# A change to a kernel

A Trainium2 kernel in raw Bass. Each change is traced through the code before it is run; then its result is given, and at the end why.

## The inputs

From the reference program:

~~~python
kernel_name = 'mk_seq_postln_d1_jaxref_r4_b46bf4'
~~~

The reference program's inputs, by name, type and shape:

~~~text
L0_attn_x: float32 [2, 2048, 256]
L0_attn_w_qkv: float32 [768, 256]
L0_attn_w_o: float32 [256, 256]
L0_attn_ln1_g: float32 [256]
L0_attn_ln1_b: float32 [256]
L0_attn_ln2_g: float32 [256]
L0_attn_ln2_b: float32 [256]
L0_attn_mlp_w1: float32 [1024, 256]
L0_attn_mlp_b1: float32 [1024]
L0_attn_mlp_w2: float32 [256, 1024]
L0_attn_mlp_b2: float32 [256]
L0_ffn_wqkv: float32 [2, 256, 1536]
L0_ffn_q_scale: float32 [2, 64]
L0_ffn_k_scale: float32 [2, 64]
L0_ffn_wo: float32 [2, 512, 256]
L0_ffn_ln_g: float32 [2, 256]
L0_ffn_ln_b: float32 [2, 256]
L0_ffn_w1: float32 [2, 256, 1364]
L0_ffn_b1: float32 [2, 1364]
L0_ffn_w2: float32 [2, 682, 256]
L0_ffn_b2: float32 [2, 256]
~~~

## The kernel

This version passes the check below. Parts that the changes do not touch are left out, as marked.

~~~python
from contextlib import ExitStack
import concourse.bass as bass
import numpy as np
from concourse import mybir
F32 = mybir.dt.float32
F32R = mybir.dt.float32r
ALU = mybir.AluOpType
ACT = mybir.ActivationFunctionType
AX = mybir.AxisListType
P = 128
B, SEQ, D = 2, 2048, 256
TOK = B * SEQ
NCH = TOK // P
U = 4
ITERS = NCH // U
KD = D // P
GT = 4 * P
NGRP = TOK // GT
LAYERS = 2
# ... lines 20 to 25 left out
        self.NH, self.DH = heads, dim
# ... lines 27 to 34 left out
        self.WCOLS = KD * self.QKV + self.KO * D
# ... lines 36 to 40 left out
ATT_A = Attention(heads=16, dim=16, rows=48, row_step=64, ahead=1)
ATT_B = Attention(heads=8, dim=64, rows=64, row_step=64, ahead=2)
class Mlp:
    def __init__(self, hidden, tile, gated):
        self.H, self.FT, self.gated = hidden, tile, gated
# ... lines 46 to 48 left out
        self.WCOLS = KD * self.IN + self.NF * D
MLP_A = Mlp(4 * D, P, False)
MLP_B = Mlp(int(D * 4 * 2 / 3), 114, True)
WA = max(ATT_A.WCOLS, ATT_B.WCOLS)
WM = max(MLP_A.WCOLS, MLP_B.WCOLS)
def build(nc, io):
    x_state = nc.dram_tensor("x_state", ((LAYERS + 1) * TOK, D), F32, kind="Internal").ap()
# ... lines 56 to 59 left out
    with ctx:
        def sbuf(name, shape, dt=F32, at=ctx):
            return at.enter_context(nc.sbuf_tensor(name, shape, dt))
        def sem(name):
            return ctx.enter_context(nc.semaphore(name))
        bank = [ctx.enter_context(nc.psum_tensor(f"bank{i}", [P, 512], F32)) for i in range(8)]
        work = bank[0:3]
# ... lines 67 to 71 left out
        wm_hi, wm_lo = sbuf("wm_hi", [P, WM], F32R), sbuf("wm_lo", [P, WM], F32R)
        ident = sbuf("ident", [P, P])
        zero_row = sbuf("zero_row", [P, 2, P])
        minus_half = sbuf("minus_half", [P, 16])
# ... lines 76 to 81 stand in the diff
        v_tok = [sbuf(f"v_tok{i}", [P, 512], at=at_ctx) for i in range(U)]
        masked = [sbuf(f"masked{i}", [P, 512], at=at_ctx) for i in range(2)]
        probs = [sbuf(f"probs{i}", [P, 512], at=at_ctx) for i in range(2)]
        pt = [sbuf(f"pt{i}", [P, 512], at=at_ctx) for i in range(2)]
        neg_max = sbuf("neg_max", [P, 16], at=at_ctx)
        row_sum = sbuf("row_sum", [P, 2, 16], at=at_ctx)
        inv_sum = sbuf("inv_sum", [P, 16], at=at_ctx)
        o_tok = sbuf("o_tok", [P, 512], at=at_ctx)
        o_hi, o_lo = sbuf("o_hi", [P, 512], F32R, at_ctx), sbuf("o_lo", [P, 512], F32R, at_ctx)
        y_out = sbuf("y_out", [P, 2, D], at=at_ctx)
        mask = sbuf("mask", [P, 2 * P], at=at_ctx)
        mask0 = sbuf("mask0", [P, 2 * P], at=at_ctx)
        mask0_prev = sbuf("mask0_prev", [P, ITERS, P], at=at_ctx)
        b_ctx = ExitStack()
        rope_in = sbuf("rope_in", [P, U, D], at=b_ctx)
        rope = sbuf("rope", [P, 4, 64], at=b_ctx)
        rope_scale = sbuf("rope_scale", [P, 4, 64], at=b_ctx)
        qk = [sbuf("q_tok", [P, 512], at=b_ctx), sbuf("k_tok", [P, 512], at=b_ctx)]
# ... lines 100 to 111 left out
        stats = sbuf("stats", [P, 6], at=a_ctx)
        mean_var = sbuf("mean_var", [P, 2], at=a_ctx)
        var_eps = sbuf("var_eps", [P, 1], at=a_ctx)
        rstd = sbuf("rstd", [P, 1], at=a_ctx)
        q_stack = sbuf("q_stack", [P, 16, 4, 16], F32R, a_ctx)
        k_stack = sbuf("k_stack", [P, 16, 4, 16], F32R, a_ctx)
        q_t_a = sbuf("q_t_a", [P, ATT_A.NT, P], F32R, a_ctx)
        k_t_a = sbuf("k_t_a", [P, ATT_A.NT, (U + 1) * P], F32R, a_ctx)
# ... lines 120 to 138 stand in the diff
        g_sum = [sbuf(f"g_sum{i}", [P, 4, D], at=m_ctx) for i in range(2)]
        g_new = sbuf("g_new", [P, 4, D], at=m_ctx)
        g_fin = sbuf("g_fin", [P, 4, D], at=m_ctx)
        m_ctx.close()
        consts_loaded = sem("consts_loaded")
# ... lines 144 to 146 left out
        wa_loaded, wm_loaded = sem("wa_loaded"), sem("wm_loaded")
        wa_split, wm_split = sem("wa_split"), sem("wm_split")
        wa_hi_done, wm_hi_done = sem("wa_hi_done"), sem("wm_hi_done")
        def sems(prefix, names):
# ... lines 151 to 169 stand in the diff
                if not isinstance(v, int):
                    eng.lower_val(v)
# ... lines 172 to 195 left out
        def sp_attention(sp, c, S, layer):
            gated = c is ATT_B
            def load(n_local, slot):
                rows = bass.ds(n_local * P, P) if not isinstance(n_local, int) else slice(n_local * P, n_local * P + P)
                if c is ATT_A:
                    sp.dma_start(x_in[:, slot, 0:2, :].rearrange("p a d -> p (a d)"),
                                 io["x"][rows, :]).then_inc(S[f"load{slot}"], 16)
                    return
                srow = bass.ds(layer * TOK + n_local * P, P)
                hrow = bass.ds(layer * (TOK + P) + n_local * P, P)
                s = S[f"load{slot}"]
                sp.dma_start(x_in[:, slot, 0:3:2, :], x_state[srow, :].rearrange("p (a d) -> p a d", a=2)).then_inc(s, 16)
                sp.dma_start(x_in[:, slot, 1, :], x_state_sh[hrow, :]).then_inc(s, 16)
                sp.dma_start(rope_in[:, slot, :], io["rope"][rows, :]).then_inc(s, 16)
            def prologue(base):
# ... lines 211 to 219 left out
                else:
                    sp.dma_start(mask[:], io["mask_b"]).then_inc(S["params"], 16)
                    sp.dma_start(mask0[:], io["mask_b"]).then_inc(S["params"], 16)
                    sp.dma_start(mask0_prev[:], io["mask_b0"]).then_inc(S["params"], 16)
                    sp.dma_start(rope_scale[:].rearrange("p a d -> p (a d)"),
                                 io["rope_scale"][bass.ds(layer * P, P), :]).then_inc(S["params"], 16)
# ... lines 226 to 232 left out
            def step(g, e, j, g_local, more):
                sp.wait_ge(S["y_ready"], g + 1)
                rows = bass.ds(g_local * P, P) if not isinstance(g_local, int) else slice(g_local * P, g_local * P + P)
                hrows = bass.ds(g_local * P + 1, P) if not isinstance(g_local, int) else \
                    slice(g_local * P + 1, g_local * P + 1 + P)
                sp.dma_start(x_mid[rows, :], y_out[:, e % 2, :]).then_inc(S[f"store{e % 2}"], 16)
                if gated:
# ... lines 240 to 245 stand in the diff
                sp.wait_ge(S[f"store{e}"], n * (NCH // 2) + n if layer is None else
# ... lines 247 to 275 stand in the diff
                                   1 if layer is None else layer + 2)
            base = 0 if layer is None else layer * NGRP
            def store(t_local, t):
                s = S["store"]
                if c is MLP_A:
                    sp.wait_ge(S["fin_ready"], t + 1)
                    sp.dma_start(token_rows(x_state, t_local * GT), g_fin[:]).then_inc(s, 16)
                    sp.dma_start(token_rows(x_state_sh, t_local * GT + 1, slice(0, P)), g_fin[:, :, P:D]).then_inc(s, 16)
                    return
                sp.dma_start(token_rows(x_state, (layer + 1) * TOK + t_local * GT), g_new[:]).then_inc(s, 16)
                sp.dma_start(token_rows(x_state_sh, (layer + 1) * (TOK + P) + t_local * GT + 1, slice(0, P)),
                             g_new[:, :, P:D]).then_inc(s, 16)
                sp.wait_ge(S["fin_ready"], t + 1)
                sp.dma_start(token_rows(io["out"], t_local * GT), g_fin[:]).then_inc(S["out_store"], 16)
            n = 32
            with sp.Fori(0, NGRP // 2 - 1) as i:
                t0 = sp.snap(i * 2) if layer is None else sp.snap(layer * NGRP + i * 2)
# ... lines 293 to 298 stand in the diff
                store(NGRP - 2 + e, base + NGRP - 2 + e)
            sp.wait_ge(S["store"], base * n + (n * NGRP + n))
            if c is MLP_B:
                sp.wait_ge(S["out_store"], base * 16 + (16 * NGRP + 16))
            at = SEQ if c is MLP_A else (layer + 1) * (TOK + P) + SEQ
            r = slice(at, at + 1) if isinstance(at, int) else bass.ds(at, 1)
            sp.dma_start(x_state_sh[r, :], zero_row[0:1, 1, :]).then_inc(zero_rows_stored, 16)
        @block.sync
        def _(sp):
            for e in range(2):
                sp.sem_inc(SA[f"store{e}"], 16)
                sp.sem_inc(SB[f"store{e}"], 32)
            sp.sem_inc(MA["store"], 32)
            sp.sem_inc(MB["store"], 32)
# ... lines 313 to 323 stand in the diff
                sp_attention(sp, ATT_B, SB, layer)
                sp_mlp(sp, MLP_B, MB, layer)
# ... lines 326 to 330 left out
        def pe_attention(pe, c, S, layer):
# ... lines 332 to 336 left out
            def project(n, part, n_before=None):
                if part == 0:
                    pe.wait_ge(S["h_hi"], n + 1)
                    pe.wait_ge(S["h_lo"], n + 1)
                if c is ATT_A:
# ... lines 342 to 344 left out
                    done = S[["q_proj", "v_proj"][part]]
                else:
# ... lines 347 to 349 left out
                    done = S[["q_proj", "k_proj", "v_proj"][part]]
# ... lines 351 to 353 left out
                mm.then_inc(done, 1)
            def transpose_x(m, slot):
                if c is ATT_A:
                    pe.wait_ge(S["z_ready"], m + 1)
                    src = z[:, :]
                else:
                    pe.wait_ge(S[f"load{slot}"], load_count(c, m, slot))
                    src = x_in[:, slot, 0:2, :].rearrange("p a d -> p (a d)")
                for k in range(KD):
                    mm = nc.tensor.transpose(work[1][:, k * P:k * P + P], src[:, k * P:k * P + P], ident[:])
                mm.then_inc(S["xt_ready"], 1)
            def transpose_tiles(bank_, source, tile0, done):
                for i in range(4):
                    mm = nc.tensor.transpose(bank_[:, i * P:i * P + P], source[:, (tile0 + i) * P:(tile0 + i + 1) * P],
                                             ident[:])
# ... lines 369 to 376 stand in the diff
                    pe.wait_ge(S["kt_copied"], n * 2 + (part - 1))
                src = (k_stack if part < 2 else q_stack)[:].rearrange("p h s d -> p (h s d)").bitcast(F32)
                transpose_tiles(work[1 + part % 2], src, 4 * (part % 2), S["kt_ready" if part < 2 else "qt_ready"])
            def transpose_qk(n, projected):
                for i, (rotated, squared, done) in enumerate((("q_rot", "q_squared", "qt_ready"),
                                                              ("k_rot", "k_squared", "kt_ready"))):
                    if projected is not None:
                        pe.wait_ge(S[squared], projected + 1)
# ... lines 385 to 406 left out
            def value_pair(g, e, p):
                by, k, per = evacuator(c, p)
# ... lines 409 to 449 left out
            def step_a(g, e, j, g_local, more):
                for p in range(c.NP):
# ... lines 452 to 461 left out
                    if p == 0:
                        pe.wait_ge(S["v_copied"], g + 1)
# ... lines 464 to 473 left out
                    if p == 6 and more[2]:
                        transpose_x(g + 2, (e + 2) % U)
# ... lines 476 to 481 stand in the diff
                for p in range(c.NP):
# ... lines 483 to 487 left out
                    if p == 0:
                        pe.wait_ge(S["v_copied"], g + 1)
# ... lines 490 to 497 left out
                if more[1]:
# ... lines 499 to 504 stand in the diff
            per = 16 if c is ATT_A else 48
            return (n - slot) * (per // U) + per
        def evacuator(c, p):
# ... lines 508 to 514 stand in the diff
            w2_lo = wm_lo[:, KD * c.IN:c.WCOLS].rearrange("p (k n) -> p k n", k=c.NF)
            h_banks, xt_banks = bank[0:4], bank[4:6]
            y_banks = [bank[6:8], bank[2:4]]
            def transpose_z(t):
                pe.wait_ge(S["z_ready"], t + 1)
                for k in range(KD):
                    for i in range(4):
                        mm = nc.tensor.transpose(xt_banks[k][:, i * P:i * P + P], g_z[:, i, k * P:k * P + P], ident[:])
                mm.then_inc(S["xt_ready"], 1)
            def hidden(t, f, steady):
                r = c.rows[f]
                if c.gated:
                    if f >= 2:
                        pe.wait_ge(S["hid_ready"], t * c.NF + (f - 1))
# ... lines 529 to 542 left out
            def down(t, half):
                for f in range(c.NF):
                    r = c.rows[f]
                    if half == 0:
                        pe.wait_ge(S["u_hi"], t * c.NF + (f + 1))
                        if c.gated:
                            pe.wait_ge(S[["u_lo_dve", "u_lo_pool"][f % 2]], t * 3 + (f // 2 + 1))
# ... lines 550 to 555 left out
                mm.then_inc(S["y_ready"], 1)
            def group(t, more, steady=True):
                pe.wait_ge(S["h_hi"], t + 1)
                pe.wait_ge(S["h_lo"], t + 1)
                for f in range(c.NF):
                    hidden(t, f, steady)
                if more:
                    transpose_z(t + 1)
# ... lines 564 to 571 stand in the diff
                group(pe.snap(i + 0) if layer is None else pe.snap(layer * NGRP + i), True)
            group(base + (NGRP - 1), False)
        @block.tensor
        def _(pe):
            pe.wait_ge(consts_loaded, 16)
            pe_attention(pe, ATT_A, SA, None)
# ... lines 578 to 593 left out
        def dve_attention(v, c, S, layer):
# ... lines 595 to 599 left out
            def layer_norm_stats(m, slot):
                v.wait_ge(S[f"load{slot}"], load_count(c, m, slot))
                nc.vector.bn_stats(stats[:], x_in[:, slot, 0:2, :].rearrange("p a d -> p (a d)")).then_inc(S["ln_stats"], 1)
                wait_apart(v, (S["ln_stats"], m + 1))
                nc.vector.bn_aggr(mean_var[:], stats[:]).then_inc(S["ln_aggr"], 1)
                v.wait_ge(S["ln_aggr"], m + 1)
                nc.vector.tensor_scalar_add(var_eps[:], mean_var[:, 1:2], EPS).then_inc(S["ln_var"], 1)
            def normalize(m, slot):
                v.wait_ge(S["ln_rstd"], m + 1)
                nc.vector.tensor_scalar(z[:], x_in[:, slot, 0:2, :].rearrange("p a d -> p (a d)"), mean_var[:, 0:1], rstd[:], ALU.subtract,
                                        ALU.mult).then_inc(S["z_ready"], 1)
            def h_transposed(m):
                v.wait_ge(S["xt_ready"], m + 1)
                if c is ATT_A:
                    for k in range(KD):
                        ins = nc.vector.tensor_scalar(h32[:, k * P:k * P + P], work[1][:, k * P:k * P + P],
                                                      vec_a[:, k:k + 1], vec_a[:, 2 + k:3 + k], ALU.mult, ALU.add)
                    ins.then_inc(S["h32_ready"], 1)
                else:
                    v.wait_ge(S["h_hi"], m + 1)
# ... lines 620 to 633 stand in the diff
                                        ALU.add).then_inc(S["norm2_part"], 1)
                if i == 1:
                    v.wait_ge(S["norm2_part"], 2 * n + 2)
# ... lines 637 to 643 stand in the diff
            def scale_rotated(n):
                for i, summed, done in ((0, "q_parts", "q_rot"), (1, "k_parts", "k_rot")):
                    v.wait_ge(S[summed], 4 * n + 4)
                    v.wait_ge(S["rnorm_ready"], n + 1)
                    r = rnorm[:, 8 * i:8 * i + 8].unsqueeze(2).to_broadcast([P, c.NH, c.DH])
                    nc.vector.tensor_tensor(heads(rot[i][:]), heads(cos_part[i][:]), r, ALU.mult).then_inc(S[done], 1)
            def copy_q_t(n, half=0):
                v.wait_ge(S["qt_ready"], n * c.TB + (half + 1))
                q_t = q_t_a if c is ATT_A else q_t_b
                nc.vector.tensor_copy(q_t[:, 4 * half:4 * half + 4, :].rearrange("p t q -> p (t q)"),
                                      work[1 + half][:]).then_inc(S["qt_copied"], 1)
# ... lines 655 to 668 left out
            def copy_probs(g, p):
                by, k, per = evacuator(c, p)
# ... lines 671 to 688 left out
            def add_residual(g, e):
                v.wait_ge(S["wo_ready"], g + 1)
                per = 16 if c is ATT_A else 32
# ... lines 692 to 727 left out
            def step_a(g, e, j, g_local, more):
                before, ms = (e - 1) % U, (e + 2) % U
                for p in range(c.NP):
# ... lines 731 to 754 left out
                    if p == 6:
                        if more[1]:
# ... lines 757 to 765 stand in the diff
                for p in range(c.NP):
                    copy_probs(g, p)
# ... lines 768 to 773 left out
                    if p == 2 and more[2]:
                        norms(n, 1)
# ... lines 776 to 781 stand in the diff
                    it = layer * ITERS + (j + 2)
                normalize_heads(g, e)
                if more[1]:
                    mask_pair(g + 1, (e + 1) % U, 0, it)
                split_o(g)
                if more[1]:
# ... lines 788 to 793 stand in the diff
            x = qk[i][:].rearrange("p (h d) -> p h d", d=64)
            half = 32
            def table(a, lo, hi):
                return rope[:, a, lo:hi].unsqueeze(1).to_broadcast([P, 8, hi - lo])
            engine.tensor_tensor(cos_part[i][:].rearrange("p (h d) -> p h d", d=64), x, table(2 * i, 0, 64),
                                 ALU.mult).then_inc(done, 1)
            s = squares[i][:].rearrange("p (h d) -> p h d", d=64)
# ... lines 801 to 809 stand in the diff
                return g_in[slot][:, i, 0:2, :].rearrange("p a d -> p (a d)")
            def norm_stats(t, slot):
                v.wait_ge(S[f"load{slot}"], m_load_count(c, t, slot))
                for i in range(4):
                    ins = nc.vector.bn_stats(g_stats[:, i, :], ln_in(slot, i))
                ins.then_inc(S["stats"], 1)
                wait_apart(v, (S["stats"], t + 1))
                for i in range(4):
                    ins = nc.vector.bn_aggr(g_mv[:, i, :], g_stats[:, i, :])
                ins.then_inc(S["aggr"], 1)
                v.wait_ge(S["aggr"], t + 1)
                nc.vector.tensor_scalar_add(g_ve[:], g_mv[:, :, 1], EPS).then_inc(S["var"], 1)
            def normalize(t, slot):
                v.wait_ge(S["rstd"], t + 1)
                for i in range(4):
                    ins = nc.vector.tensor_scalar(g_z[:, i, :], ln_in(slot, i), g_mv[:, i, 0:1],
                                                  g_rstd[:, i:i + 1], ALU.subtract, ALU.mult)
                ins.then_inc(S["z_ready"], 1)
            def gain_bias(t):
                v.wait_ge(S["xt_ready"], t + 1)
                for k in range(KD):
                    nc.vector.tensor_scalar(g_h32[:, k, :], bank[4 + k][:], vec[:, g0c + k:g0c + k + 1],
                                            vec[:, g0c + 2 + k:g0c + 3 + k], ALU.mult, ALU.add).then_inc(S["h32_ready"], 1)
            def value(t, f):
# ... lines 834 to 839 left out
                nc.vector.scalar_tensor_tensor(hid[f % 2][0:r, :], bank[(2 * f + 1) % 4][0:r, :], vec[0:r, 4 + f:5 + f],
                                               gate[f % 2][0:r, :], ALU.add, ALU.mult).then_inc(S["hid_ready"], 1)
            def low(t, f):
# ... lines 843 to 845 left out
                if c.gated:
                    v.wait_ge(S["hid_ready"], t * c.NF + (f + 1))
                nc.vector.tensor_tensor(u_lo[0:r, f, :], src[f % 2][0:r, :], u_hi[0:r, f, :].bitcast(F32),
                                        ALU.subtract).then_inc(S["u_lo_dve"], 1)
            def second_product(t, slot):
                v.wait_ge(S["res_ready"], t + 1)
                if c is MLP_B:
                    v.wait_ge(S["store"], t * 32 + 32)
                for i in range(4):
                    if i % 2 == 0:
                        v.wait_ge(S["y_ready"], t * 2 + (i // 2 + 1))
                    y = bank[(6, 7, 2, 3)[i]]
# ... lines 858 to 863 stand in the diff
                for i in range(4):
                    ins = nc.vector.bn_stats(f_stats[:, i, :], g_sum[slot][:, i, :])
# ... lines 866 to 872 left out
            def finish(t, slot):
                if c is MLP_A:
                    v.wait_ge(S["store"], t * 32 + 32)
                else:
                    v.wait_ge(S["out_store"], t * 16 + 16)
# ... lines 878 to 882 left out
            def group(t, slot, more, steady=True):
                for f in range(c.NF):
# ... lines 885 to 894 left out
                    if f == 2 and more:
                        norm_stats(t + 1, 1 - slot)
                    if f == 4 and more:
                        normalize(t + 1, 1 - slot)
                if more:
# ... lines 900 to 909 stand in the diff
                for e in range(2):
                    group(t0 + e, 1 - e, True)
# ... lines 912 to 923 left out
        def split_high(a, hi, loaded, hi_done, cols, i, before):
            a.wait_ge(loaded, before * 16 + 16)
            at = piece(cols, i)
            nc.scalar.activation(hi[:, at], w_raw[:, at], ACT.Copy).then_inc(hi_done, 1)
        def act_attention(a, c, S, layer):
            k_t = k_t_a if c is ATT_A else k_t_b
            if c is ATT_A:
# ... lines 931 to 937 stand in the diff
                    a.wait_ge(S["h32_ready"], m + 1)
                    nc.scalar.activation(h_hi[:], h32[:], ACT.Copy).then_inc(S["h_hi"], 1)
                else:
                    a.wait_ge(S["xt_ready"], m + 1)
                    nc.scalar.activation(h_hi[:], work[1][:, 0:D], ACT.Copy).then_inc(S["h_hi"], 1)
            def copy_qkv(n, slot, part, steady=True):
# ... lines 944 to 954 stand in the diff
                    return
# ... lines 956 to 964 stand in the diff
                    nc.scalar.activation(v_tok[slot][:], work[0][:], ACT.Copy).then_inc(S["v_copied"], 1)
            def copy_k_t(n, slot, half=0):
                a.wait_ge(S["kt_ready"], n * c.TB + (half + 1))
                src = work[(1 + half) if c is ATT_A else 2][:].rearrange("p (t q) -> p t q", q=P)
# ... lines 969 to 971 left out
                nc.scalar.activation(k_t[:, rows, (slot + 1) * P:(slot + 2) * P], src, ACT.Copy).then_inc(S["kt_copied"], 1)
# ... lines 973 to 982 left out
            def copy_probs(g, p):
                by, k, per = evacuator(c, p)
# ... lines 985 to 1012 left out
            def step_a(g, e, j, g_local, more):
                ns = (e + 1) % U
                for p in range(c.NP):
# ... lines 1016 to 1028 left out
                        split_mlp_high(pieces_of_step(c, j, e)[p - 2])
                    if p == 6 and more[2]:
# ... lines 1031 to 1036 stand in the diff
                    copy_probs(g, p)
                    if p + 2 < c.NP:
# ... lines 1039 to 1047 left out
                    exponentials(g + 1, e + 1, 0)
                if more[3]:
# ... lines 1050 to 1057 stand in the diff
                nc.scalar.activation(g_h_hi[:], g_h32[:], ACT.Copy).then_inc(S["h_hi"], 1)
            def gates(t, f):
                r = c.rows[f]
                if c.gated:
                    a.wait_ge(S["in_ready"], t * (2 * c.NF) + (2 * f + 1))
                    if f >= 2:
                        a.wait_ge(S["hid_ready"], t * c.NF + (f - 1))
                    src = bank[(2 * f) % 4]
                else:
                    a.wait_ge(S["in_ready"], t * c.NF + (f + 1))
                    if f >= 2:
                        a.wait_ge(S["u_lo_dve"], t * c.NF + (f - 1))
                    src = bank[f % 4]
                nc.scalar.activation(gate[f % 2][0:r, :], src[0:r, :], ACT.Gelu,
                                     bias=vec[0:r, b0 + f:b0 + f + 1]).then_inc(S["gate_ready"], 1)
            def high(t, f):
                r = c.rows[f]
                src = hid if c.gated else gate
                a.wait_ge(S["hid_ready"] if c.gated else S["gate_ready"], t * c.NF + (f + 1))
                if f == 0:
                    pass
                nc.scalar.activation(u_hi[0:r, f, :], src[f % 2][0:r, :], ACT.Copy).then_inc(S["u_hi"], 1)
            def group(t, more, splits=False):
                gates(t, 0)
                for f in range(c.NF):
                    if f + 1 < c.NF:
                        gates(t, f + 1)
                    high(t, f)
                    for i in range(2 * f, min(SPLIT, 2 * f + 2)) if splits else []:
                        split_high(a, wa_hi, wa_loaded, wa_hi_done, ATT_B.WCOLS, i, 1 if layer is None else layer + 2)
# ... lines 1088 to 1094 stand in the diff
            group(base + (NGRP - 1), False)
        @block.scalar
        def _(a):
            act_attention(a, ATT_A, SA, None)
            act_mlp(a, MLP_A, MA, None)
# ... lines 1100 to 1102 left out
        def pool_attention(pool, c, S, layer):
            def set_start(base):
                wait_apart(pool, (S["load0"], 16 if layer is None else layer * (48 * ITERS) + 48))
                if c is ATT_B:
                    nc.gpsimd.memset(k_t_b[:, :, 0:P], 0.0).then_inc(S["phase_set"], 1)
                else:
                    nc.gpsimd.memset(q_stack[:].rearrange("p h s d -> p (h s d)").bitcast(F32), 0.0)
                    nc.gpsimd.memset(k_stack[:].rearrange("p h s d -> p (h s d)").bitcast(F32), 0.0).then_inc(
# ... lines 1111 to 1114 left out
                nc.gpsimd.tensor_tensor(rstd[:], var_eps[:], minus_half[:, 0:1], ALU.pow).then_inc(S["ln_rstd"], 1)
            def h_low(m):
                pool.wait_ge(S["h_hi"], m + 1)
                nc.gpsimd.tensor_tensor(h_lo[:], h32[:], h_hi[:].bitcast(F32), ALU.subtract).then_inc(S["h_lo"], 1)
# ... lines 1119 to 1133 left out
                nc.gpsimd.tensor_tensor(rnorm[:], norm2c[:], minus_half[:], ALU.pow).then_inc(S["rnorm_ready"], 1)
                pool.wait_ge(S["k_parts"], 4 * n + 3)
                nc.gpsimd.tensor_tensor(cos_part[1][:], cos_part[1][:], squares[1][:], ALU.add).then_inc(S["k_parts"], 1)
            def prologue(base):
# ... lines 1138 to 1143 left out
                else:
                    pool.wait_ge(S["params"], layer * 64 + 64)
# ... lines 1146 to 1149 left out
            def step(g, e, j, g_local, more):
# ... lines 1151 to 1154 left out
                elif more[2]:
                    tables(g + 2, (e + 2) % U, True)
# ... lines 1157 to 1163 stand in the diff
                pool.wait_ge(S["var"], t + 1)
                nc.gpsimd.tensor_tensor(g_rstd[:], g_ve[:], minus_half[:, 0:4], ALU.pow).then_inc(S["rstd"], 1)
            def h_low(t):
                pool.wait_ge(S["h_hi"], t + 1)
                nc.gpsimd.tensor_tensor(g_h_lo[:], g_h32[:], g_h_hi[:].bitcast(F32), ALU.subtract).then_inc(S["h_lo"], 1)
            def residual(t, slot, steady):
                pool.wait_ge(S[f"load{slot}"], m_load_count(c, t, slot))
# ... lines 1171 to 1178 left out
            def low(t, f):
                r = c.rows[f]
                pool.wait_ge(S["u_hi"], t * c.NF + (f + 1))
                nc.gpsimd.tensor_tensor(u_lo[0:r, f, :], hid[f % 2][0:r, :], u_hi[0:r, f, :].bitcast(F32),
                                        ALU.subtract).then_inc(S["u_lo_pool"], 1)
# ... lines 1184 to 1186 left out
            def group(t, slot, more, before=True, steady=True):
# ... lines 1188 to 1195 left out
                if c.gated:
                    low(t, 5)
# ... lines 1198 to 1206 stand in the diff
                t0 = pool.snap(i * 2 + 2) if layer is None else pool.snap(layer * NGRP + i * 2 + 2)
                for e in range(2):
                    group(t0 + e, e, True)
            group(base + (NGRP - 2), 0, True)
            for i in range(SPLIT):
                split_low(pool, nc.gpsimd, wa_lo, wa_hi, wa_hi_done, wa_split, ATT_B.WCOLS, i,
# ... lines 1213 to 1222 left out
def contraction_tiles(w, tile=P):
# ... lines 1224 to 1226 left out
    for i in range(tiles):
        part = w[i * tile:(i + 1) * tile]
# ... lines 1229 to 1246 left out
def rope_tables():
# ... lines 1248 to 1253 left out
    base = ((half + np.float32(0.4 * dim)) / np.float32(1.4 * dim)).astype(np.float32)
    power = ((t - SEQ // 2) / np.float32(window // 2)).astype(np.float32)
    scale = np.power(base[None, :], power[:, None]).astype(np.float32)
# ... lines 1257 to 1260 left out
def kernel(L0_attn_x, L0_attn_w_qkv, L0_attn_w_o, L0_attn_ln1_g, L0_attn_ln1_b, L0_attn_ln2_g, L0_attn_ln2_b,
# ... lines 1262 to 1296 left out
    arrays, io = {}, {}
    for name, arr in data.items():
        arrays[f"in_{name}"] = np.ascontiguousarray(arr)
        io[name] = nc.dram_tensor(f"in_{name}", arrays[f"in_{name}"].shape, F32, kind="ExternalInput").ap()
    io["out"] = nc.dram_tensor("out_x", (TOK, D), F32, kind="ExternalOutput").ap()
# ... lines 1302 to 1304 left out
~~~

## The check

Each version is built for the chip and then run in the instruction-level simulator with its race detector on. The run must end, and the outputs must be finite and agree with the reference within bounds. A version can fail by a data race, a semaphore race, a deadlock, NaN or inf, wrong values, a read of memory that it has not written, or a refusal by the build. The simulator fills memory that was never written with NaN and refuses most reads of bytes that still belong to an earlier tile. The race detector takes semaphore waits and drains, with what follows from them, as order. Queue order serves between TensorE's matmuls and transposes, except in the row-tile case below; on another engine it does not order a compute instruction's write after an earlier compute instruction's read, whatever the distance. It also counts as data races, when nothing orders them, two engines on one PSUM bank and 32-partition quadrant, reads included; two matmuls from different row tiles of one tiling mode into one bank and quadrant; and two Pool instructions in which different Q7 cores both read or both write the same 16 partitions, the cores being counted from each operand's start partition. A wait on an engine's compute instruction covers its earlier compute instructions. Most reads of SBUF or PSUM bytes last written under another tensor's name are refused, padding included.

## Change 1, to the kernel above

~~~diff
--- before.py
+++ after.py
@@ -76,6 +76,14 @@
         vec_a = sbuf("vec_a", [P, 16])
         vec_b = sbuf("vec_b", [P, 16])
         row_b2 = sbuf("row_b2", [P, D])
+        g_in = [sbuf(f"g_in{i}", [P, 4, 3, P]) for i in range(2)]
+        g_z = sbuf("g_z", [P, 4, D])
+        g_stats = sbuf("g_stats", [P, 4, 6])
+        g_mv = sbuf("g_mv", [P, 4, 2])
+        g_ve = sbuf("g_ve", [P, 4])
+        g_rstd = sbuf("g_rstd", [P, 4])
+        g_h32 = sbuf("g_h32", [P, KD, GT])
+        g_h_hi, g_h_lo = sbuf("g_h_hi", [P, KD, GT], F32R), sbuf("g_h_lo", [P, KD, GT], F32R)
         at_ctx = ExitStack()
         x_in = sbuf("x_in", [P, U, 3, P], at=at_ctx)
         h_hi, h_lo = sbuf("h_hi", [P, D], F32R, at_ctx), sbuf("h_lo", [P, D], F32R, at_ctx)
@@ -120,19 +128,11 @@
         a_ctx.close()
         at_ctx.close()
         m_ctx = ExitStack()
-        g_in = [sbuf(f"g_in{i}", [P, 4, 3, P], at=m_ctx) for i in range(2)]
         g_old = [sbuf(f"g_old{i}", [P, 4, D], at=m_ctx) for i in range(2)]
-        g_z = sbuf("g_z", [P, 4, D], at=m_ctx)
-        g_stats = sbuf("g_stats", [P, 4, 6], at=m_ctx)
-        g_mv = sbuf("g_mv", [P, 4, 2], at=m_ctx)
-        g_ve = sbuf("g_ve", [P, 4], at=m_ctx)
-        g_rstd = sbuf("g_rstd", [P, 4], at=m_ctx)
         f_stats = sbuf("f_stats", [P, 4, 6], at=m_ctx)
         f_mv = sbuf("f_mv", [P, 4, 2], at=m_ctx)
         f_ve = sbuf("f_ve", [P, 4], at=m_ctx)
         f_rstd = sbuf("f_rstd", [P, 4], at=m_ctx)
-        g_h32 = sbuf("g_h32", [P, KD, GT], at=m_ctx)
-        g_h_hi, g_h_lo = sbuf("g_h_hi", [P, KD, GT], F32R, m_ctx), sbuf("g_h_lo", [P, KD, GT], F32R, m_ctx)
         gate = [sbuf(f"gate{i}", [P, GT], at=m_ctx) for i in range(2)]
         hid = [sbuf(f"hid{i}", [P, GT], at=m_ctx) for i in range(2)]
         u_hi, u_lo = sbuf("u_hi", [P, 8, GT], F32R, m_ctx), sbuf("u_lo", [P, 8, GT], F32R, m_ctx)
@@ -151,19 +151,21 @@
             return {n: sem(f"{prefix}_{n}") for n in names.split()}
         att_names = """load0 load1 load2 load3 store0 store1 params phase_set
             ln_stats ln_aggr ln_var ln_rstd z_ready xt_ready h32_ready h_hi h_lo
-            q_proj k_proj v_proj q_hi k_hi q_lo k_lo q_copied k_copied v_copied q_squared k_squared norm2_part norm2_ready rnorm_ready
+            q_proj k_proj v_proj qk_hi qk_lo v_copied q_squared k_squared norm2_part norm2_ready rnorm_ready
             rope_ready q_parts k_parts q_rot k_rot qt_ready kt_ready qt_copied kt_copied
             mask0_ready scores_ready masked_ready probs_ready pt_ready pt_dve pt_act pv_done
             inv_ready o_ready ot_ready o_hi o_lo wo_ready y_ready"""
         SA = sems("a", " ".join(n for n in att_names.split() if n not in
-                                "k_proj q_copied k_copied q_squared k_squared norm2_part norm2_ready rnorm_ready rope_ready q_parts k_parts q_rot k_rot".split()))
+                                "k_proj q_squared k_squared norm2_part norm2_ready rnorm_ready rope_ready q_parts k_parts q_rot k_rot".split()))
         SB = sems("b", " ".join(n for n in att_names.split() if n not in
-                                "ln_stats ln_aggr ln_var ln_rstd z_ready h32_ready q_hi k_hi q_lo k_lo".split()))
-        mlp_names = """load0 load1 store out_store params stats aggr var rstd z_ready xt_ready h32_ready h_hi h_lo
+                                "ln_stats ln_aggr ln_var ln_rstd z_ready h32_ready qk_hi qk_lo".split()))
+        mlp_names = """load0 load1 old0 old1 store out_store params stats aggr var rstd z_ready xt_ready h32_ready h_hi h_lo
             in_ready gate_ready hid_ready u_hi u_lo_dve u_lo_pool y_ready y_added res_ready
             f_sum f_stats f_aggr f_var f_rstd fin_ready"""
-        MA = sems("ma", " ".join(n for n in mlp_names.split() if n not in ("hid_ready", "u_lo_pool")))
+        MA = sems("ma", " ".join(n for n in mlp_names.split() if n not in ("hid_ready", "u_lo_pool", "out_store")))
         MB = sems("mb", mlp_names)
+        def next_mlp(c):
+            return MLP_A if c is ATT_A else MLP_B
         def wait_apart(eng, *waits):
             values = [(s, v if isinstance(v, int) else eng.snap(v)) for s, v in waits]
             for _, v in values:
@@ -240,6 +242,12 @@
                     sp.dma_start(x_mid_sh[hrows, :], y_out[:, e % 2, P:D]).then_inc(S[f"store{e % 2}"], 16)
                 if not isinstance(j, int) or j < ITERS - 1:
                     load(g_local + U, e)
+                elif e == 0:
+                    n, used = (32 if gated else 16), 2 * GT // P // 2
+                    for i in range(2):
+                        sp.wait_ge(S[f"store{i}"], n * used + n if layer is None else
+                                   layer * (n * (NCH // 2)) + (n * used + n))
+                    sp_mlp(sp, next_mlp(c), MA if c is ATT_A else MB, layer, opening=True)
             attention_loop(sp, c, layer, prologue, step)
             n = 32 if gated else 16
             for e in range(2):
@@ -247,29 +255,34 @@
                            layer * (n * (NCH // 2)) + (n * (NCH // 2) + n))
             if gated:
                 sp.dma_start(x_mid_sh[SEQ:SEQ + 1, :], zero_row[0:1, 1, :]).then_inc(zero_rows_stored, 16)
-        def sp_mlp(sp, c, S, layer):
+        def sp_mlp(sp, c, S, layer, opening=False):
             def token_rows(ap, start, cols=slice(0, D)):
                 r = bass.ds(start, GT) if not isinstance(start, int) else slice(start, start + GT)
                 return ap[r, cols].rearrange("(c p) d -> p c d", p=P)
+            def load_old(t_local, slot):
+                sp.dma_start(g_old[slot][:], token_rows(io["x"] if c is MLP_A else x_state, t_local * GT)).then_inc(
+                    S[f"old{slot}"], 16)
             def load(t_local, slot):
                 s = S[f"load{slot}"]
                 halves = [g_in[slot][:, :, i, :] for i in range(3)]
                 if c is MLP_A:
                     sp.dma_start(g_in[slot][:, :, 0:2, :].rearrange("p c a d -> p c (a d)"),
                                  token_rows(x_mid, t_local * GT)).then_inc(s, 16)
-                    sp.dma_start(g_old[slot][:], token_rows(io["x"], t_local * GT)).then_inc(s, 16)
                     return
                 sp.dma_start(halves[0], token_rows(x_mid, t_local * GT, slice(0, P))).then_inc(s, 16)
                 sp.dma_start(halves[1], token_rows(x_mid_sh, t_local * GT, slice(0, P))).then_inc(s, 16)
                 sp.dma_start(halves[2], token_rows(x_mid, t_local * GT, slice(P, D))).then_inc(s, 16)
-                sp.dma_start(g_old[slot][:], token_rows(x_state, t_local * GT)).then_inc(s, 16)
-            load(0, 0)
-            if c is MLP_A:
-                sp.dma_start(row_b2[:], io["b2_a"]).then_inc(S["params"], 16)
-            else:
-                sp.dma_start(row_b2[:], io["b2_b"][bass.ds(layer * P, P), :]).then_inc(S["params"], 16)
-                sp.dma_start(vec_b[:], io["vec_b"][bass.ds(layer * P, P), :]).then_inc(S["params"], 16)
-            load(1, 1)
+            if opening:
+                load(0, 0)
+                if c is MLP_A:
+                    sp.dma_start(row_b2[:], io["b2_a"]).then_inc(S["params"], 16)
+                else:
+                    sp.dma_start(vec_b[:], io["vec_b"][bass.ds(layer * P, P), :]).then_inc(S["params"], 16)
+                    sp.dma_start(row_b2[:], io["b2_b"][bass.ds(layer * P, P), :]).then_inc(S["params"], 16)
+                load(1, 1)
+                return
+            load_old(0, 0)
+            load_old(1, 1)
             if c is MLP_B:
                 sp.wait_ge(zero_rows_stored, layer * 32 + 32)
             load_attention_weights(sp, io["w_att_b"][0:P, :] if c is MLP_A else io["w_att_b"][P:2 * P, :],
@@ -293,6 +306,7 @@
                 for e in range(2):
                     sp.wait_ge(S["f_sum"], t0 + (e + 1))
                     load(i * 2 + e + 2, e)
+                    load_old(i * 2 + e + 2, e)
                     store(i * 2 + e, t0 + e)
             for e in range(2):
                 sp.wait_ge(S["f_sum"], base + (NGRP - 1 + e))
@@ -313,11 +327,11 @@
             sp.sem_inc(MB["out_store"], 16)
             sp.dma_start(ident[:], io["ident"]).then_inc(consts_loaded, 16)
             sp.wait_ge(consts_set, 1)
-            sp_attention(sp, ATT_A, SA, None)
             sp.dma_start(x_mid_sh[0:1, :], zero_row[0:1, 0, :]).then_inc(first_zero_stored, 16)
             for l in range(LAYERS + 1):
                 at = l * (TOK + P)
                 sp.dma_start(x_state_sh[at:at + 1, :], zero_row[0:1, 0, :]).then_inc(first_zero_stored, 16)
+            sp_attention(sp, ATT_A, SA, None)
             sp.wait_ge(first_zero_stored, 16 * (LAYERS + 2))
             sp_mlp(sp, MLP_A, MA, None)
             with sp.Fori(0, LAYERS) as layer:
@@ -369,8 +383,7 @@
                 mm.then_inc(done, 1)
             def transpose_stack(n, part):
                 if part == 0:
-                    pe.wait_ge(S["q_lo"], n + 1)
-                    pe.wait_ge(S["k_lo"], n + 1)
+                    pe.wait_ge(S["qk_lo"], 2 * n + 2)
                 elif part == 1:
                     pe.wait_ge(S["v_copied"], n + 1)
                 else:
@@ -476,6 +489,7 @@
                 if not more[1]:
                     value_pair(g, e, c.NP - 1)
                     output(g, more)
+                    pe_mlp(pe, next_mlp(c), MA, layer, opening=True)
                     out_project(g)
             def step(g, e, j, g_local, more):
                 n = g + c.AHEAD
@@ -499,6 +513,8 @@
                     score_pair(g + 1, (e + 1) % U, 1)
                 if more[c.AHEAD + 1]:
                     transpose_x(n + 1, (e + c.AHEAD + 1) % U)
+                if not more[1]:
+                    pe_mlp(pe, next_mlp(c), MB, layer, opening=True)
                 out_project(g)
             attention_loop(pe, c, layer, prologue, step_a if c is ATT_A else step)
         def load_count(c, n, slot):
@@ -508,7 +524,7 @@
             if c is ATT_A:
                 return ("pt_dve", p // 2, 4) if p % 2 == 0 else ("pt_act", p // 2, 4)
             return ("pt_dve", 0, 1) if p == 0 else ("pt_act", p - 1, 3)
-        def pe_mlp(pe, c, S, layer):
+        def pe_mlp(pe, c, S, layer, opening=False):
             w1_hi = wm_hi[:, 0:KD * c.IN].rearrange("p (k n) -> p k n", k=KD)
             w1_lo = wm_lo[:, 0:KD * c.IN].rearrange("p (k n) -> p k n", k=KD)
             w2_hi = wm_hi[:, KD * c.IN:c.WCOLS].rearrange("p (k n) -> p k n", k=c.NF)
@@ -564,8 +580,9 @@
                 down(t, 0)
                 down(t, 1)
             base = 0 if layer is None else pe.snap(layer * NGRP)
-            transpose_z(base)
-            pe.wait_ge(consts_loaded, 16)
+            if opening:
+                transpose_z(base)
+                return
             pe.wait_ge(wm_split, SPLIT if layer is None else layer * SPLIT + 2 * SPLIT)
             group(base, True, False)
             with pe.Fori(1, NGRP - 1) as i:
@@ -620,14 +637,13 @@
                     nc.vector.tensor_tensor(h_lo[:], work[1][:, 0:D], h_hi[:].bitcast(F32),
                                             ALU.subtract).then_inc(S["h_lo"], 1)
             def split_qk_low(n):
-                v.wait_ge(S["k_hi"], n + 1)
-                v.wait_ge(S["q_hi"], n + 1)
+                v.wait_ge(S["qk_hi"], 2 * n + 2)
                 q_src = work[1][:, 0:256].rearrange("p (h d) -> p h d", d=c.DH)
                 k_src = work[1][:, 256:512].rearrange("p (h d) -> p h d", d=c.DH)
                 nc.vector.scalar_tensor_tensor(q_stack[:, :, 2, :], q_src, c.DH ** -0.5, q_stack[:, :, 0, :].bitcast(F32),
-                                               ALU.mult, ALU.subtract).then_inc(S["q_lo"], 1)
+                                               ALU.mult, ALU.subtract).then_inc(S["qk_lo"], 1)
                 nc.vector.tensor_tensor(k_stack[:, :, 1, :], k_src, k_stack[:, :, 0, :].bitcast(F32),
-                                        ALU.subtract).then_inc(S["k_lo"], 1)
+                                        ALU.subtract).then_inc(S["qk_lo"], 1)
             def norms(n, i):
                 v.wait_ge(S[["q_squared", "k_squared"][i]], n + 1)
                 nc.vector.tensor_reduce(norm2[:, 8 * i:8 * i + 8], heads(squares[i][:]), AX.X,
@@ -637,7 +653,7 @@
                     nc.vector.tensor_scalar_max(norm2c[:], norm2[:], 1e-24).then_inc(S["norm2_ready"], 1)
             def rotate_q(n):
                 v.wait_ge(S["rope_ready"], n + 1)
-                v.wait_ge(S["q_copied"], n + 1)
+                v.wait_ge(S["q_squared"], n + 1)
                 rotate(nc.vector, 0, S["q_parts"])
                 v.wait_ge(S["q_parts"], 4 * n + 3)
                 nc.vector.tensor_tensor(cos_part[0][:], cos_part[0][:], squares[0][:], ALU.add).then_inc(S["q_parts"], 1)
@@ -757,9 +773,12 @@
                             copy_q_t(g + 1, 1)
                         if more[2]:
                             h_transposed(g + 2)
+                    if not more[1] and p in (5, 7):
+                        dve_mlp(v, next_mlp(c), MA, layer, opening=(p - 5) // 2)
                 if not more[1]:
                     normalize_heads(g, e)
                     split_o(g)
+                    dve_mlp(v, next_mlp(c), MA, layer, opening=2)
                     add_residual(g, e)
             def step(g, e, j, g_local, more):
                 n, m, ms = g + c.AHEAD, g + c.AHEAD + 1, (e + c.AHEAD + 1) % U
@@ -776,6 +795,8 @@
                         rotate_q(n)
                     if p == 3 and more[1]:
                         copy_q_t(g + 1)
+                    if not more[1] and p in (0, 3):
+                        dve_mlp(v, next_mlp(c), MB, layer, opening=p // 3)
                 it = None
                 if e == U - 1 and more[1]:
                     make_mask0(j + 1)
@@ -788,6 +809,8 @@
                     mask_pair(g + 1, (e + 1) % U, 1)
                 if more[c.AHEAD + 1]:
                     h_transposed(m)
+                if not more[1]:
+                    dve_mlp(v, next_mlp(c), MB, layer, opening=2)
                 add_residual(g, e)
             attention_loop(v, c, layer, prologue, step_a if c is ATT_A else step)
         def rotate(engine, i, done):
@@ -801,9 +824,9 @@
             engine.tensor_tensor(s[:, :, 0:half], x[:, :, half:64], table(2 * i + 1, 0, half), ALU.mult).then_inc(done, 1)
             engine.tensor_tensor(s[:, :, half:64], x[:, :, 0:half], table(2 * i + 1, half, 64), ALU.mult).then_inc(done, 1)
         def m_load_count(c, t, slot):
-            per = 32 if c is MLP_A else 64
+            per = 16 if c is MLP_A else 48
             return (t - slot) * (per // 2) + per
-        def dve_mlp(v, c, S, layer):
+        def dve_mlp(v, c, S, layer, opening=None):
             vec = vec_a if c is MLP_A else vec_b
             g0c = 4 if c is MLP_A else 0
             def ln_in(slot, i):
@@ -858,6 +881,7 @@
                     nc.vector.tensor_tensor(g_new[:, i, :], y[:, 0:D], g_sum[slot][:, i, :],
                                             ALU.add).then_inc(S["y_added"], 1)
                 v.wait_ge(S["y_added"], t * 4 + 4)
+                v.wait_ge(S[f"old{slot}"], (t - slot) * 8 + 16)
                 nc.vector.tensor_tensor(g_sum[slot][:], g_new[:], g_old[slot][:], ALU.add).then_inc(S["f_sum"], 1)
             def finish_stats(t, slot):
                 v.wait_ge(S["f_sum"], t + 1)
@@ -900,10 +924,15 @@
                     gain_bias(t + 1)
                 second_product(t, slot)
             base = 0 if layer is None else v.snap(layer * NGRP)
-            v.wait_ge(S["params"], 16 if layer is None else layer * 32 + 32)
-            norm_stats(base, 0)
-            normalize(base, 0)
-            gain_bias(base)
+            if opening == 0:
+                norm_stats(base, 0)
+            if opening == 1:
+                normalize(base, 0)
+            if opening == 2:
+                v.wait_ge(S["params"], 16 if layer is None else layer * 32 + 32)
+                gain_bias(base)
+            if opening is not None:
+                return
             group(base, 0, True, False)
             with v.Fori(0, NGRP // 2 - 1) as i:
                 t0 = v.snap(i * 2 + 1) if layer is None else v.snap(layer * NGRP + i * 2 + 1)
@@ -931,7 +960,7 @@
                 for i in range(SPLIT):
                     split_high(a, wa_hi, wa_loaded, wa_hi_done, c.WCOLS, i, 0)
             def split_mlp_high(i):
-                split_high(a, wm_hi, wm_loaded, wm_hi_done, (MLP_A if c is ATT_A else MLP_B).WCOLS, i,
+                split_high(a, wm_hi, wm_loaded, wm_hi_done, next_mlp(c).WCOLS, i,
                            0 if layer is None else layer + 1)
             def h_high(m):
                 if c is ATT_A:
@@ -944,11 +973,10 @@
                 if c is ATT_A:
                     if part == 0:
                         a.wait_ge(S["q_proj"], n + 1)
-                        for i, scale, out, done in ((0, c.DH ** -0.5, q_stack[:, :, 0:2, :], "q_hi"),
-                                                    (1, 1.0, k_stack[:, :, 0:3:2, :], "k_hi")):
+                        for i, scale, out in ((0, c.DH ** -0.5, q_stack[:, :, 0:2, :]), (1, 1.0, k_stack[:, :, 0:3:2, :])):
                             src = work[1][:, i * 256:i * 256 + 256].rearrange("p (h d) -> p h d", d=c.DH)
                             nc.scalar.activation(out, src.unsqueeze(2).to_broadcast([P, c.NH, 2, c.DH]), ACT.Copy,
-                                                 scale=scale).then_inc(S[done], 1)
+                                                 scale=scale).then_inc(S["qk_hi"], 1)
                     elif part == 1:
                         a.wait_ge(S["v_proj"], n + 1)
                         nc.scalar.activation(v_tok[slot][:, 0:c.OC], work[2][:, 0:c.OC], ACT.Copy).then_inc(S["v_copied"], 1)
@@ -956,9 +984,9 @@
                 if part < 2:
                     if steady:
                         a.wait_ge(S[["q_parts", "k_parts"][part]], 4 * n)
-                    proj, copied, squared = (("q_proj", "q_copied", "q_squared"), ("k_proj", "k_copied", "k_squared"))[part]
+                    proj, squared = (("q_proj", "q_squared"), ("k_proj", "k_squared"))[part]
                     a.wait_ge(S[proj], n + 1)
-                    nc.scalar.activation(qk[part][:], work[1 + part][:], ACT.Copy).then_inc(S[copied], 1)
+                    nc.scalar.activation(qk[part][:], work[1 + part][:], ACT.Copy)
                     nc.scalar.activation(squares[part][:], work[1 + part][:], ACT.Square).then_inc(S[squared], 1)
                 else:
                     a.wait_ge(S["v_proj"], n + 1)
@@ -1031,6 +1059,7 @@
                         h_high(g + 2)
                 if not more[1]:
                     o_high(g)
+                    act_mlp(a, next_mlp(c), MA, layer, opening=True)
             def step(g, e, j, g_local, more):
                 n, ns = g + 2, (e + 2) % U
                 for p in range(c.NP):
@@ -1050,8 +1079,10 @@
                     h_high(g + 3)
                 if more[1]:
                     exponentials(g + 1, e + 1, 1)
+                else:
+                    act_mlp(a, next_mlp(c), MB, layer, opening=True)
             attention_loop(a, c, layer, prologue, step_a if c is ATT_A else step)
-        def act_mlp(a, c, S, layer):
+        def act_mlp(a, c, S, layer, opening=False):
             vec, b0 = (vec_a, 8) if c is MLP_A else (vec_b, 10)
             def h_high(t):
                 a.wait_ge(S["h32_ready"], t * KD + KD)
@@ -1088,7 +1119,9 @@
                 if more:
                     h_high(t + 1)
             base = 0 if layer is None else a.snap(layer * NGRP)
-            h_high(base)
+            if opening:
+                h_high(base)
+                return
             with a.Fori(0, NGRP - 2) as i:
                 group(a.snap(i + 0) if layer is None else a.snap(layer * NGRP + i), True)
             group(base + (NGRP - 2), True, True)
@@ -1157,7 +1190,7 @@
                     rotate_k(g + 2, True)
                 for i in pieces_of_step(c, j, e):
                     split_low(pool, nc.gpsimd, wm_lo, wm_hi, wm_hi_done, wm_split,
-                              (MLP_A if c is ATT_A else MLP_B).WCOLS, i, 0 if layer is None else layer + 1)
+                              next_mlp(c).WCOLS, i, 0 if layer is None else layer + 1)
             attention_loop(pool, c, layer, prologue, step)
         def pool_mlp(pool, c, S, layer):
             def inverse_std(t):
@@ -1198,9 +1231,9 @@
                 if more:
                     h_low(t + 1)
             base = 0 if layer is None else pool.snap(layer * NGRP)
-            pool.wait_ge(S["params"], 16 if layer is None else layer * 32 + 32)
             inverse_std(base)
             h_low(base)
+            pool.wait_ge(S["params"], 16 if layer is None else layer * 32 + 32)
             group(base, 0, True, False, False)
             group(base + 1, 1, True, True, False)
             with pool.Fori(0, NGRP // 2 - 2) as i:
~~~

### Trace

1. Hunks in order.
   - g_in, g_z, g_stats, g_mv, g_ve, g_rstd, g_h32, g_h_hi and g_h_lo leave m_ctx for the permanent region. m_ctx now starts with g_old.
   - Semaphores: q_hi/k_hi become qk_hi, q_lo/k_lo become qk_lo, q_copied/k_copied go, old0/old1 appear, and MA loses out_store.
   - SP: at e == 0 of the last j, waits on store0/store1, then `sp_mlp(..., opening=True)` (g_in, row_b2, vec_b). load_old becomes separate, and the first-zero DMAs move earlier.
   - PE: transpose_z of group 0 (banks 4, 5) moves before the last out_project; a consts_loaded wait goes.
   - DVE: three openings in the last attention step; an old wait in second_product; load counts 16/48.
   - ACT: the opening h_high, qk_hi, and a Copy with no increment. Pool: the params wait moves after h_low.

2. Semaphore merges. ACT makes two qk_hi increments per chunk, and DVE waits `2 * n + 2`. DVE makes two qk_lo increments, and PE waits `2 * n + 2`. Each has a single producer engine. The unincremented Copy into qk precedes the Square that increments q_squared on ACT, and rotate_q waits `S["q_squared"], n + 1`; a wait on an engine's compute instruction covers its earlier compute instructions. Pool's rotate_k waits are in left-out lines. MA["out_store"] is touched only under `c is MLP_B` or `else` arms or behind MLP_A's early `return`, so its removal leaves no lookup. Semaphore total: A −2, B −2, MA +1, MB +2, so it falls by one.

3. Load counts. MLP_A issues one g_in DMA per group: t=0 waits 16, t=2 waits 2*8+16=32. MLP_B issues three: 48, then 96. For old: t=0 slot 0 waits 16, t=2 waits 32, t=1 slot 1 waits 16. The last pair, t=6 and t=7, waits 64 on each slot, matching four loads each. These agree.

4. Does SP's opening read x_mid too early? used = 2*512/128/2 = 4. For A the wait is 16*4+16 = 80 on each parity: the initial 16 plus four stores, chunks 0 to 7, which are the 1024 rows of groups 0 and 1. For B it is 32*4+32 = 160 plus layer*512. The DVE gate on reuse of y_out, in add_residual, keeps one store per parity in flight. x_mid_sh row 0 is covered because `sp.wait_ge(first_zero_stored, ...)` stands before any ATT_B phase, and MLP_A reads only x_mid. Closed.

5. Can the openings deadlock? DVE's norm_stats at p=5 (A) or p=0 (B) of the last step needs SP's load, issued after y_ready 29, which is already met. normalize needs rstd from Pool, which must finish its attention share first. Pool's last split_low needs wm_hi_done from ACT, and the printed ACT lines need nothing from DVE's normalize. ACT's opening and PE's transpose_z come before out_project, which add_residual needs. DVE issues gain_bias before add_residual, and gain_bias needs only that transpose and params. No cycle shows. Whether banks 4 and 5 are free of attention readers at that point lies in left-out lines.

6. Space. Growth in the attention phase is 12288+4096+96+32+16+16+4096+8192 = 28832 bytes. The total cannot be formed because of left-out buffers; a rough sum of the visible ones and likely weight buffers stays near 196 KiB, below the 208 KiB the Trainium skill gives as usable.

7. Which waits went with the move? Formerly group 0's g_in load came after `attention_loop` and SP's final waits on store0/store1, so every write to an m_ctx buffer in group 0 was behind the end of all attention stores. Now g_in loads come early, and only load_old keeps that order. Which m_ctx buffers alias bytes still in use?
   - Attention offsets from at_ctx's start: x_in to 6144, h_hi/h_lo to 8192, v_tok to 16384, masked to 20480, probs to 24576, pt to 28672, small ones to 28928, o_tok to 30976, o_hi to 33024, o_lo to 35072, y_out 35072 to 37120.
   - m_ctx: g_old to 8192, f_stats to f_rstd to 8352, gate to 12448, hid to 16544, u_hi to 32928, u_lo 32928 to 49312, 2048 bytes per f.
   - u_lo[:, 1, :] covers 34976 to 37024, that is, y_out slot 0 and nearly all of slot 1. A few bytes of padding change nothing.

8. g_old over x_in and h_hi/h_lo: load_old follows SP's final store waits, hence y_ready 32 and the last x_in read. gate over v_tok: ACT waits in_ready, and PE's hidden matmuls come after its value_pair matmuls, which the Trainium skill says complete in program order. u_hi over probs, pt, o_tok and o_hi: in_ready follows out_project, which consumes the split output. These close.

9. u_lo over y_out: does group 0's write wait for the last stores? SP reads y_out by `sp.dma_start(x_mid[rows, :], y_out[:, e % 2, :]).then_inc(S[f"store{e % 2}"], 16)` for chunks 30 and 31. In MLP_A, DVE's `low(0, 1)` writes u_lo after u_hi 2. Going back: u_hi from ACT gates, from in_ready, from PE's group after h_hi, h_lo and wm_split. h_hi comes from h32_ready, gain_bias and the early load. None descends from store0 of chunk 30 or store1 of chunk 31. DVE's add_residual for chunk 31 guards slot 1 against chunk 29's store only. y_ready says that y_out was written, not that the DMA has read it. The first later wait that does descend from those stores is `v.wait_ge(S[f"old{slot}"], ...)` in second_product, after all the low calls of the group. The three left-out lines in low must hold r, src and the u_hi wait; nothing there had reason to name an attention store.

10. The same in MLP_B: Pool's low for odd f writes u_lo[0:r, 1, :], after hid and u_hi, again with only the early load behind it. There the stores from y_out to x_mid and x_mid_sh both read. So it repeats in each layer. The Trainium skill says of DMA that only the full completion semaphore shows that a transfer is done, and no such wait stands before these writes.

11. Weighing: counts, merges and the opening's DRAM reads close; the PSUM use of banks 4 and 5 stays unseen and would fail in the same class. The unordered pair of step 9, the DMA read of y_out against the write of u_lo[:, 1, :], follows from printed layout and waits and is first met at group 0 of MLP_A. The forecast is a data race.

Verdict before the run: it fails with a data race (chance of passing: 10 in 100).

### Result

The version failed with a data race.

~~~text
PsumBankConflict: PSUM bank conflict (core 0): PE WRITE(bank0) and the earlier DVE READ(bank0) both use PSUM bank 0, partitions 0-31, and nothing orders them: the earlier instruction is DVE instruction #1633 and engine PE is only synchronized with DVE instructions through #1632.
Prior Instruction I-6269 : DVE TensorTensor wait:S[a_store1]>=256 out=[dt.float32@y_out_set+256:[[512, 128], [1, 256]]] in=[dt.float32@bank0_set:[[512, 128], [1, 256]], dt.float32@x_in_set+1152:[[1536, 128], [1, 256]]] op=AluOpType.add  update:S[a_y_ready]++1
Current Instruction I-2835 :  PE Matmult wait:S[ma_h_lo]>=1 out=[dt.float32@bank0_set:[[512, 128], [1, 512]]] in=[dt.float32r@g_h_hi_set:[[1024, 128], [1, 512]], dt.float32r@wm_hi_set:[[4264, 128], [1, 128]]] start_tensor_calc=True stop_tensor_calc=False tile_size=(128, 128) tile_position=(0, 0) 
~~~

## Trying a fix

The message pairs PE's first `hidden` matmul of MLP_A (current, writes bank0, holding `ma_h_lo` >= 1) with `add_residual` of chunk 31 (prior, DVE #1633, reads bank0 and writes y_out+256; its `a_store1` >= 256 is 16 plus fifteen stores). PE knows DVE only through #1632. The change set `dve_mlp(..., opening=2)` before `add_residual(g, e)`, so `h_hi` and `h_lo` no longer follow that read; both `step_a` and `step` do this. Step 9's fault, y_out's last DMA reads against `u_lo[:, 1, :]`, remains as well. Before group 0, PE has to follow that read, and in this layout the `u_lo` writes have to follow both last stores. The final store0/store1 counts give both, since SP stores chunk 31 after `y_ready`. Placed in `pe_mlp`, the waits reach DVE, ACT and Pool through `in_ready`, and keep the early opening.

~~~diff
--- before.py
+++ after.py
@@ -585,4 +585,8 @@
                 return
             pe.wait_ge(wm_split, SPLIT if layer is None else layer * SPLIT + 2 * SPLIT)
+            att, per = (SA, 16) if c is MLP_A else (SB, 32)
+            for e in range(2):
+                pe.wait_ge(att[f"store{e}"], per * (NCH // 2) + per if layer is None else
+                           layer * (per * (NCH // 2)) + (per * (NCH // 2) + per))
             group(base, True, False)
             with pe.Fori(1, NGRP - 1) as i:
~~~

The final counts are 272 for MLP_A and 544 plus layer * 512 for MLP_B, the same values SP waits for. They follow `y_ready` 32, hence the bank0 read, and the DMA reads of y_out; writes to `u_lo` follow `in_ready`. No cycle appears, because out_project precedes the waits on PE and the stores need nothing later. The next layer's increments follow the waits. The remaining risk is MLP_B's opening, whose banks and split waits rest partly on left-out lines. Chance of passing: 80 in 100.

The patched version passed the check.

The pass confirms that the waits order the bank 0 pair in the simulator; the patched version was not run on a chip. It cures the fault and closes step 9's y_out pair too, which no run tested alone. In the forecast, "They follow `y_ready` 32" holds of store1 in MLP_A; store0's count follows 31. Group 0's matmuls no longer overlap the last stores; `y_ready` would do for bank 0, with store waits before the `u_lo` writes.

## Why change 1 failed

The deciding rule, that two engines may not use one bank and quadrant unordered, stands in the check's text and in the Trainium skill's PSUM page. Before the change, `gain_bias(base)` ran on DVE after the attention loop, and a wait on an engine's compute instruction covers its earlier compute instructions. PE's wait on `h_hi`, through ACT's `h_high` and `h32_ready`, therefore covered `add_residual`.

The y_out pair falls under the rule of steps 9 and 10: before a compute engine writes over a DMA's source, its order must rest on that DMA's completion, directly or through later waits.

A chip can be harmed: that page gives a collision error with wrong reads, and the matmul may also overwrite the projection before it is read. How often the timing would meet is not run.

The trace in hindsight. The outcome was forecast rightly, by another cause than the one reported. Step 9 decided it, with the y_out bytes; recounted, 34976 to 37024 against 35072 to 37120 stands, padding aside. No message names that pair, so it is likely, not run. The patched version's store waits order it as well, so its pass does not show whether the pair alone would have been reported.

Step 5 noted that "DVE issues gain_bias before add_residual" but used it only against deadlock. Its claim that ACT's opening comes before out_project is unsupported: that opening waits on `h32_ready` from gain_bias, and no printed line orders it before out_project. Its "the printed ACT lines need nothing from DVE's normalize" holds of the lines up to the last `split_mlp_high`, but not of ACT's opening, which needs normalize through `z_ready`, `xt_ready` and `h32_ready`. Step 11's "is first met at group 0 of MLP_A" is not false of y_out, but it missed the bank 0 matmul, which comes in the same group before any u_lo write. Its "PSUM use of banks 4 and 5" watched the wrong bank; in the simulator the pass settles that doubt. Steps 5 and 9 rested partly on left-out lines.

To carry over. When a phase's opening work moves ahead of the previous phase's last instructions or waits on an engine, list every later wait that covered them through queue order, and recheck each PSUM bank and reused SBUF buffer that those instructions touch or those waits protected.
